# A change to a kernel

A Trainium2 kernel in raw Bass. Each change is traced through the code before it is run; then its result is given, and at the end why.

## The inputs

From the reference program:

~~~python
kernel_name = 'mk_macaron_d1_jaxref_r4_b8b996'
~~~

The reference program's inputs, by name, type and shape:

~~~text
L0_attn_x: float32 [2, 2048, 256]
L0_attn_in_proj_w: float32 [1024, 256]
L0_attn_conv_w: float32 [512, 1, 4]
L0_attn_conv_b: float32 [512]
L0_attn_x_proj_w: float32 [272, 512]
L0_attn_dt_proj_w: float32 [128, 16]
L0_attn_dt_proj_b: float32 [128]
L0_attn_A_log: float32 [128]
L0_attn_D: float32 [512]
L0_attn_C_proj_w: float32 [512, 128]
L0_attn_out_proj_w: float32 [256, 512]
L0_ffn_w_gate: int32 [768, 256]
L0_ffn_w_up: int32 [768, 256]
L0_ffn_w_down: int32 [256, 768]
~~~

## The kernel

This version passes the check below. Parts that the changes do not touch are left out, as marked.

~~~python
from contextlib import ExitStack
import concourse.bass as bass
from concourse import mybir
P = 128
B, L, D = 2, 2048, 256
TILE = 512
NB = TILE // P
STEPS = L // TILE
KD = D // P
HID = 768
HC = HID // P
INNER = 512
IC = INNER // P
N = 128
RANK = 16
TAPS = 4
# ... lines 17 to 20 left out
F32, F16, BF16, I32 = mybir.dt.float32, mybir.dt.float16, mybir.dt.bfloat16, mybir.dt.int32
U32 = mybir.dt.uint32
ALU = mybir.AluOpType
ACT = mybir.ActivationFunctionType
AX = mybir.AxisListType
RING = 4
# ... lines 27 to 29 left out
def has(part, h):
    return {"A": -1 <= h <= LAST - 2, "B": 0 <= h <= LAST - 1, "C": 1 <= h <= LAST}[part]
def tensor_order(h):
# ... lines 33 to 39 stand in the diff
        steps = [("ix", "B"), ("turn", "C"), ("iz", "B"), ("gu0", "C"), ("gu1", "C"), ("gu2", "C"),
                 ("xp", "B"), ("turn", "A"), ("down", "C"), ("gu0", "A"), ("gu1", "A"), ("gu2", "A"),
                 ("cp", "B"), ("down", "A")]
    steps += [("out0", "B"), ("out1", "B"), ("turn", "Bnext"), ("out2", "B")]
    return [(what, part, h) for what, part in steps if has("A" if part == "Bnext" else part, h)]
# ... lines 45 to 51 stand in the diff
        number[family, part, h] = count[family]
        count[family] += n
        return number[family, part, h]
    for what, part, h in (step for at in range(-1, LAST + 1) for step in tensor_order(at)):
        if what == "turn":
            take("turn", part, h)
        elif what in ("down", "out0"):
            take("token", part, h)
# ... lines 60 to 66 stand in the diff
            if what == "gu0":
                take("ffn", part, h)
            at = take("ring", what + part, h, 4)
# ... lines 70 to 75 left out
        elif what in ("ix", "iz", "cp"):
# ... lines 77 to 80 left out
NUMBER, READER = plan()
# ... lines 82 to 90 left out
    def has(self, part):
        return has(part, self.h)
    def at(self, first, family):
        return first + PER_LOOP[family] * self.i
    def number(self, family, part, more=0, back=0):
        return self.at(NUMBER[family, part, self.h - back] + more, family)
    def index(self, more=0):
        return self.at(self.h + more, "half")
    def tile(self, part):
        return (self.h + 1) // 2 - (part == "C") + self.i
    def chunk(self, part, c, up=0):
        return f"gu{c // 2}{part}", 2 * (c % 2) + up
    def bank(self, key, n):
        at = NUMBER["ring", key, self.h] + n
        return at % RING, at // RING + 1 + PER_LOOP["ring"] // RING * self.i
    def before(self, key, n):
        at = NUMBER["ring", key, self.h] + n - RING
# ... lines 108 to 111 left out
def wait(eng, sem, value):
    if not isinstance(value, int) or value > 0:
        eng.wait_ge(sem, value)
def macaron(nc, x, in_w, conv_w, conv_b, xp_w, dt_w, dt_b, a_log, d_skip, c_w, out_w, wg, wu, wd, out):
    with ExitStack() as ctx:
        def sb(name, shape, dt=F32):
            return ctx.enter_context(nc.sbuf_tensor(name, shape, dt))
        def psum(name):
            return ctx.enter_context(nc.psum_tensor(name, [P, 512], F32))
        def sem(name):
            return ctx.enter_context(nc.semaphore(name))
# ... lines 123 to 129 stand in the diff
        HL = [sb(f"hl{s}", [P, HC, TILE], F16) for s in S2]
        XI = [sb(f"xi{s}", [P, IC, TILE + 4]) for s in S2]
        XC = [sb(f"xc{s}", [P, IC, TILE]) for s in S2]
        SZ = [sb(f"sz{s}", [P, IC, TILE]) for s in S2]
# ... lines 134 to 139 stand in the diff
        DL = sb("dl", [P, TILE])
        DA = sb("da", [P, TILE])
        EX = sb("ex", [P, TILE])
# ... lines 143 to 146 left out
        ST, MV, MN, VO, VI, VE, RS = ({k: sb(f"{name}_{k}", [P, NB, *w]) for k in ("A", "Bnext", "C")}
# ... lines 148 to 150 left out
        IDN = sb("idn", [P, P])
        WG2, WG3, WU2, WU3 = (sb(n, [P, KD, HID], BF16) for n in ("wg2", "wg3", "wu2", "wu3"))
        WD2, WD3 = (sb(n, [P, HC, D], BF16) for n in ("wd2", "wd3"))
        WG = sb("wg", [P, KD, HID], BF16)
        WU = sb("wu", [P, KD, HID], BF16)
# ... lines 156 to 163 stand in the diff
        CB = sb("cb", [P, IC])
        DS = sb("ds", [P, IC])
        DTB = sb("dtb", [P, 1])
        AL = sb("al", [P, 1])
        A = sb("a", [P, 1])
        NM = sb("nm", [P, 1], I32)
        IA = sb("ia", [P, 1])
# ... lines 171 to 173 left out
        WMX = sb("wmx", [P, 2 * HC + KD])
# ... lines 175 to 181 left out
        HSC = sb("hsc", [P, HC])
        HSM = sb("hsm", [P, HC])
        HSI = sb("hsi", [P, HC])
# ... lines 185 to 190 stand in the diff
        NGI = HH[0][:, :, :].bitcast(I32).rearrange("p c (u f) -> p (c u) f", f=D)
        NUI = HL[0][:, :, :].bitcast(I32).rearrange("p c (u f) -> p (c u) f", f=D)
        NDI = HH[1][:, :, :].bitcast(I32).rearrange("p c t -> p (c t)").rearrange("p (a h) -> p a h", h=HID)
        NG = SZ[0][:, 0:3, :].rearrange("p c (u f) -> p (c u) f", f=D)
        NU = SZ[1][:, 0:3, :].rearrange("p c (u f) -> p (c u) f", f=D)
        ND = YU[0][:, 0:3, :].rearrange("p c t -> p (c t)").rearrange("p (a h) -> p a h", h=HID)
# ... lines 197 to 202 stand in the diff
        tp = [psum(f"tp{j}") for j in range(KD)]
        dp = [psum(f"dp{j}") for j in range(2)]
        ld_x = [sem(f"ld_x{s}") for s in S2]
        ld = {n: sem("ld_" + n) for n in ("d", "i", "x", "c", "o", "dt", "small")}
        ld_g, ld_u = ([sem(f"ld_{w}{j}") for j in range(HC // 2)] for w in "gu")
        st_y = [sem(f"st_y{s}") for s in S2]
        idn_zero, idn_ready = sem("idn_zero"), sem("idn_ready")
        cast_g, cast_u, cast_d = sem("cast_g"), sem("cast_u"), sem("cast_d")
        wmx_ready, over_ready, over_full, flag_ready = (
            sem(n) for n in ("wmx_ready", "over_ready", "over_full", "flag_ready"))
        w_dve, w_act = sem("w_dve"), sem("w_act")
# ... lines 214 to 219 stand in the diff
        const_ready = sem("const_ready")
        zeroed = sem("zeroed")
        res_done = sem("res_done")
        ln_step, rs_ready = sem("ln_step"), sem("rs_ready")
        negh_ready = sem("negh_ready")
        xn_ready = sem("xn_ready")
        t_full = [sem(f"t_full{j}") for j in range(KD)]
        t_hi = [sem(f"t_hi{j}") for j in range(KD)]
        t_lo = [sem(f"t_lo{j}") for j in range(KD)]
        q_full = [sem(f"q_full{j}") for j in range(RING)]
# ... lines 230 to 235 stand in the diff
        ssm_step, hs_ready, carried = sem("ssm_step"), sem("hs_ready"), sem("carried")
        def xrows(s, t):
            return x[s, bass.ds(t * TILE, TILE), :].rearrange("(b p) d -> p b d", p=P)
# ... lines 239 to 242 left out
        def _(sp):
            sp.dma_start(XPRE[0][:, :, :], xrows(0, 0)).then_inc(ld_x[0], 16)
            for j in range(HC // 2):
                sp.dma_start(NGI[:, 2 * j:2 * j + 2, :], wg[2 * P * j:2 * P * (j + 1), :]
                             .rearrange("(c p) f -> p c f", p=P)).then_inc(ld_g[j], 16)
            sp.dma_start(NDI, wd.rearrange("(a p) h -> p a h", p=P)).then_inc(ld["d"], 16)
            sp.dma_start(XPRE[1][:, :, :], xrows(1, 0)).then_inc(ld_x[1], 16)
            sp.dma_start(NI, in_w.rearrange("(c p) f -> p c f", p=P)).then_inc(ld["i"], 16)
            sp.dma_start(NX, xp_w[RANK:RANK + N, :]).then_inc(ld["x"], 16)
            sp.dma_start(XPD[:, :], xp_w[0:RANK, :]).then_inc(ld["dt"], 16)
            sp.dma_start(DTN[:, :], dt_w).then_inc(ld["dt"], 16)
# ... lines 254 to 263 left out
                    sp.dma_start(XPRE[g.f][:, :, :], xrows(g.f, g.tile("A"))).then_inc(ld_x[g.f], 16)
# ... lines 265 to 268 left out
                        sp.dma_start(orows(g.f, g.tile("C"))[:, blocks, :], X[g.f][:, blocks, :])\
# ... lines 270 to 278 left out
        def _(pool):
            pool.memset(IDN[:, :], 0.0).then_inc(idn_zero, 1)
# ... lines 281 to 284 left out
            def root(g, k):
                pool.wait_ge(ln_step, 4 * g.number("turn", k) + 4)
                pool.tensor_tensor(RS[k][:, :], VE[k][:, :], NEGH[:, 0:NB], ALU.pow).then_inc(rs_ready, 1)
            pool.wait_ge(negh_ready, 1)
            root(Half(-1), "A")
            pool.wait_ge(ld["d"], 16)
            pool.tensor_copy(ND, NDI).then_inc(cast_d, 1)
            root(Half(0), "A")
            def hidden_low(g, k, chunks=range(HC)):
                for c in chunks:
                    pool.wait_ge(hh_ready, HC * g.number("ffn", k) + c + 1)
# ... lines 296 to 301 stand in the diff
                    pool.wait_ge(yu_half, IC * g.index() + m + 1)
# ... lines 303 to 316 stand in the diff
                if g.has("A"):
                    root(g, "Bnext")
            half(Half(-1))
# ... lines 320 to 325 left out
        @block.scalar
        def _(act):
            for j in range(HC // 2):
# ... lines 329 to 346 stand in the diff
                        act.activation(WD[:, 2 * j + 1, :], bank[:, D:2 * D], ACT.Copy,
                                       scale=HSI[:, 2 * j + 1:2 * j + 2]).then_inc(w_act, 1)
# ... lines 349 to 366 stand in the diff
                    act.activation(XH[g.f][:, kc, :], tp[kc][:, :], ACT.Copy, scale=XS).then_inc(t_hi[kc], 1)
            def hidden(g, k, chunks=range(HC + 1)):
                first = HC * NUMBER["ffn", k, g.h]
                for c in chunks:
                    n = HC * g.number("ffn", k) + c
                    if c < HC:
                        bank, uses = g.bank(*g.chunk(k, c))
                        act.wait_ge(q_full[bank], uses)
                        wait(act, h_ready, n - 1)
                        act.activation(SG[:, (first + c) % 2, :], q[bank][:, :], ACT.Silu, scale=QUANT / XS)\
                            .then_inc(sg_ready, 1)
                    if c > 0:
                        act.wait_ge(h_ready, n)
                        act.activation(HH[g.f][:, c - 1, :], H[:, (first + c - 1) % 3, :], ACT.Copy)\
                            .then_inc(hh_ready, 1)
            def conv_in(g):
                wait(act, xi_free, g.index(-1))
                for m in range(IC):
                    bank, uses = g.bank("ixB", m)
# ... lines 386 to 391 stand in the diff
                    bank, uses = g.bank("izB", m)
                    act.wait_ge(q_full[bank], uses)
                    act.activation(SZ[g.b][:, m, :], q[bank][:, :], ACT.Silu,
# ... lines 395 to 401 stand in the diff
                act.wait_ge(ssm_step, SSM_STEPS * g.index() + 1)
                act.activation(EX[:, :], DL[:, :], ACT.Relu, bias=NSM[:, 0:1], scale=NA[:, 0:1])\
                    .then_inc(ex_ready, 1)
                act.wait_ge(ex_ready, 2 * g.index() + 1)
                act.activation(EX[:, :], EX[:, :], ACT.Exp, scale=-1.0).then_inc(ex_ready, 1)
                bank, uses = g.bank("xpB", 1)
                act.wait_ge(q_full[bank], uses)
                act.activation(BM[:, :], q[bank][:, :], ACT.Copy, scale=IA[:, 0:1]).then_inc(bm_ready, 1)
            def half(g):
                if g.has("B"):
                    conv_in(g)
                if g.has("C"):
# ... lines 414 to 425 stand in the diff
                    hidden(g, "A")
                if g.has("A"):
                    norm_hi(g, "Bnext")
            fills("early")
            def scale_rows(blocks):
                act.wait_ge(rows_ready, 1)
                for c in blocks:
                    act.activation(NIS[:, c, :], NI[:, c, :], ACT.Copy, scale=RSC[:, c:c + 1]).then_inc(in_scaled, 1)
# ... lines 434 to 437 left out
            hidden(Half(-1), "A", (4,))
            scale_rows(range(2, 4))
            hidden(Half(-1), "A", (5,))
# ... lines 441 to 449 stand in the diff
            with act.Fori(0, LOOPS) as i:
                half(Half(1, i))
                half(Half(2, i))
# ... lines 453 to 455 left out
        def _(dve):
# ... lines 457 to 459 left out
            def stats(g, k, blocks):
                if k == "A":
                    dve.wait_ge(ld_x[g.f], 16 * g.tile("A") + 16)
                else:
                    before = g.number("token", "A") if k == "Bnext" else g.number("token", "B", back=1)
                    dve.wait_ge(res_done, 2 * before + 1 + (blocks[0] > 0))
                src = XPRE[g.f] if k == "A" else X[g.f]
                for b in blocks:
                    ins = dve.bn_stats(ST[k][:, b, :], src[:, b, :])
                if blocks[-1] == NB - 1:
                    ins.then_inc(ln_step, 1)
            def variance(g, k):
# ... lines 472 to 475 left out
                dve.tensor_tensor(MV[k][:, :, 2], ST[k][:, :, 2], ST[k][:, :, 5], ALU.add).then_inc(ln_step, 1)
# ... lines 477 to 482 left out
                dve.wait_ge(ln_step, at + 3)
                dve.tensor_tensor(VE[k][:, :], VO[k][:, :], VI[k][:, :], ALU.add).then_inc(ln_step, 1)
            def normalize(g, k):
# ... lines 486 to 492 stand in the diff
            def norm_lo(g, k):
                for kc in range(KD):
                    dve.wait_ge(t_hi[kc], g.number("turn", k, 1))
                    dve.scalar_tensor_tensor(out=XL[g.f][:, kc, :], in0=tp[kc][:, :], scalar=XS,
                                             in1=XH[g.f][:, kc, :], op0=ALU.mult, op1=ALU.subtract)\
                        .then_inc(t_lo[kc], 1)
            def hidden(g, k, chunks):
                for c in chunks:
                    n = HC * g.number("ffn", k) + c
                    first = HC * NUMBER["ffn", k, g.h] + c
                    bank, uses = g.bank(*g.chunk(k, c, 1))
                    dve.wait_ge(q_full[bank], uses)
                    dve.wait_ge(sg_ready, n + 1)
                    wait(dve, hl_ready, n - 2)
                    dve.scalar_tensor_tensor(out=H[:, first % 3, :], in0=SG[:, first % 2, :],
                                             scalar=HSM[:, c:c + 1], in1=q[bank][:, :],
                                             op0=ALU.mult, op1=ALU.mult).then_inc(h_ready, 1)
            def residual(g, k, j, back=0):
                s = g.b if k == "B" else g.f
                if back:
                    s = g.f
                if k == "A":
                    wait(dve, st_y[s], 32 * g.tile("A"))
                dve.wait_ge(d_full[j], g.number("token", k, 1, back))
                src = XPRE[s] if k == "A" else X[s]
                dve.scalar_tensor_tensor(
                    out=X[s][:, 2 * j:2 * j + 2, :], in0=dp[j][:, :].rearrange("p (b d) -> p b d", d=D),
                    scalar=1.0 if k == "B" else 0.5 * QUANT, in1=src[:, 2 * j:2 * j + 2, :],
                    op0=ALU.mult, op1=ALU.add).then_inc(res_done, 1)
# ... lines 522 to 585 left out
            def chain(ins):
                step[0] += 1
                ins.then_inc(small, 1)
                dve.wait_ge(small, step[0])
            def power_of_two(tile):
                chain(dve.tensor_scalar(tile.bitcast(U32), tile.bitcast(U32), 0x7F800000, None, ALU.bitwise_and))
# ... lines 592 to 611 left out
            def row_scales():
# ... lines 613 to 619 left out
                dve.tensor_scalar(RIV[:, :], RIV[:, :], 1.0 / XS, None, ALU.mult).then_inc(rows_ready, 1)
            def decay_rate():
                dve.wait_ge(ld["small"], 80)
                chain(dve.tensor_scalar(ER[:, :], AL[:, :], 87.0, -87.0, ALU.min, ALU.max))
                chain(dve.tensor_scalar(EK[:, :], ER[:, :], 1.4426950408889634, 1.5 * 2.0 ** 23, ALU.mult, ALU.add))
                chain(dve.tensor_scalar(EK[:, :], EK[:, :], -1.5 * 2.0 ** 23, None, ALU.add))
                chain(dve.scalar_tensor_tensor(out=ER[:, :], in0=EK[:, :], scalar=-0.693359375, in1=ER[:, :],
                                               op0=ALU.mult, op1=ALU.add))
                chain(dve.scalar_tensor_tensor(out=ER[:, :], in0=EK[:, :], scalar=2.12194440e-4, in1=ER[:, :],
                                               op0=ALU.mult, op1=ALU.add))
                chain(dve.tensor_scalar(EY[:, :], ER[:, :], 1.0 / 5040, 1.0 / 720, ALU.mult, ALU.add))
                for term in (120, 24, 6, 2, 1, 1):
                    chain(dve.tensor_scalar(EY[:, :], EY[:, :], ER[:, 0:1], 1.0 / term, ALU.mult, ALU.add))
                chain(dve.tensor_scalar(E2[:, :], EK[:, :], 2.0 ** 23, 127 * 2.0 ** 23, ALU.mult, ALU.add))
                chain(dve.tensor_tensor(NA[:, :], EY[:, :], E2[:, :].bitcast(F32), ALU.mult))
                chain(dve.tensor_scalar(A[:, :], NA[:, :], -1.0, None, ALU.mult))
                chain(dve.tensor_scalar(NM[:, :], NA[:, :], 1e-8, None, ALU.is_le))
# ... lines 637 to 643 stand in the diff
                    cols = slice(512 * (j % 2), 512 * (j % 2 + 1))
# ... lines 645 to 650 stand in the diff
                        n = PARTS.index((w, j))
                        w1, w2, w3 = {"g": (WG, WG2, WG3), "u": (WU, WU2, WU3), "d": (WD, WD2, WD3)}[w]
                        dve.wait_ge(parts_full, n + 1)
                        if w == "d":
                            w1, w2, w3 = (a[:, 2 * j:2 * j + 2, :] for a in (w1, w2, w3))
                            rest = SER[:, :].rearrange("p (k h) -> p k h", k=2)
                            for c in range(2):
                                ins = dve.scalar_tensor_tensor(
# ... lines 659 to 661 left out
                        else:
                            w1, w2, w3 = (a[:, :, 2 * P * j:2 * P * (j + 1)] for a in (w1, w2, w3))
                            rest = SER[:, :].rearrange("p (k h) -> p k h", k=KD)
                            ins = dve.tensor_tensor(rest, tp[1][:, :].rearrange("p (k h) -> p k h", k=KD), w1,
                                                    ALU.subtract)
                        ins.then_inc(parts_read, 1)
# ... lines 668 to 670 left out
                        dve.tensor_tensor(w3, rest, w2, ALU.subtract).then_inc(parts_step, 1)
                        dve.wait_ge(parts_step, 2 * n + 2)
            first, second = Half(-1), Half(0)
# ... lines 674 to 687 stand in the diff
            hidden_scales()
            flag = flag_value(0)
            dve.wait_ge(w_act, HC)
# ... lines 691 to 695 left out
            normalize(second, "A")
            hidden(first, "A", (2,))
            row_scales()
# ... lines 699 to 721 stand in the diff
            hidden(second, "A", (1,))
            norm_lo(first, "Bnext")
            def half(g):
                front, rear = (0, 1), (2, 3)
                B, C, A = g.has("B"), g.has("C"), g.has("A")
                if C:
                    residual(g, "B", 1, back=1)
                    stats(g, "C", rear)
# ... lines 730 to 748 left out
                if g.h == 0:
                    hidden(g, "A", (2,))
                if B:
# ... lines 752 to 757 stand in the diff
                    stats(g, "A", front)
                if C:
                    hidden(g, "C", (4,))
# ... lines 761 to 812 left out
        def _(pe):
            pe.wait_ge(idn_ready, 1)
            def turn(dst, src, ident=None):
                return pe.transpose(dst, src, IDN[:, :] if ident is None else ident)
            readers = {"sg": sg_ready, "h": h_ready, "bm": bm_ready, "pc": pc_ready, "ix": xi_ready,
                       "iz": sz_ready, "cp": yu_half, "w_act": w_act, "w_dve": w_dve}
            def turn_weights(bank, w, j):
                for n in range(4):
                    a, b = n // 2, n % 2
                    src = {"g": lambda: NG[:, 2 * j + b, P * a:P * (a + 1)],
# ... lines 823 to 836 stand in the diff
                    at = NUMBER["ring", when, -1] + n
                    if at >= RING:
# ... lines 839 to 850 stand in the diff
            def count_over(n):
                pe.wait_ge(over_ready, 2 * n + 1)
                pe.matmul(dp[0][0:1, GUD[n]], ONE[:, 0:1], OVER[:, GUD[n]], start=True, stop=True)\
# ... lines 854 to 857 left out
            def further_parts(flag, weights):
                pe.wait_ge(t_lo[1], 2 if weights[0][0] == "d" else 1)
                with pe.If(flag > 0):
                    for w, j in weights:
# ... lines 862 to 864 left out
                        turn_weights(tp[1], w, j).then_inc(parts_full, 1)
                    pe.wait_ge(parts_step, 2 * PARTS.index(weights[-1]) + 2)
            def turn_norm(g, k):
                for kc in range(KD):
                    wait(pe, t_lo[kc], g.number("turn", k))
                for b in range(NB):
# ... lines 871 to 877 stand in the diff
                n = g.number("turn", k, 1, back)
                return {kc: (t_hi[kc], n) for kc in range(KD)} | {low + kc: (t_lo[kc], n) for kc in range(KD)}
            def accumulate(out, terms, more=(), over=None, waits={}):
                for at, (w, a) in enumerate(terms):
                    if at in waits:
                        pe.wait_ge(*waits[at])
# ... lines 884 to 887 left out
                    ins = pe.matmul(out, w, a, start=(at == 0), stop=(at == len(terms) - 1))
                return ins
            def product(g, key, n, terms, more=(), waits={}):
                who, count = g.before(key, n)
                if who:
                    pe.wait_ge(readers[who], count)
                bank = g.bank(key, n)[0]
                accumulate(q[bank][:, :], terms, more, flag, waits).then_inc(q_full[bank], 1)
            def gate_up(g, k, chunks):
                for c in chunks:
                    for up, (w1, w2, w3) in enumerate(((WG, WG2, WG3), (WU, WU2, WU3))):
# ... lines 899 to 901 left out
                        product(g, *g.chunk(k, c, up), terms((w1, XH), (w1, XL)),
                                terms((w2, XH), (w3, XH), (w2, XL)),
                                waits=split_waits(g, k, KD) if c == up == 0 else {})
            def in_proj(g, z):
                for m in range(IC):
                    col = slice(INNER * z + P * m, INNER * z + P * (m + 1))
                    product(g, "izB" if z else "ixB", m,
                            [(w[:, kc, col], part[g.b][:, kc, :])
# ... lines 910 to 918 stand in the diff
                    product(g, "cpB", m, [(WC[:, P * m:P * (m + 1)], HS[g.b][:, :])])
            def onto_tokens(g, k, j, terms, more=(), blocks=(0, 1), waits={}):
                if blocks[0] == 0:
                    wait(pe, res_done, 2 * g.number("token", k) + j - 1)
                for b in blocks:
                    tok = slice(P * (2 * j + b), P * (2 * j + b + 1))
                    ins = accumulate(dp[j][:, D * b:D * (b + 1)], *([(a[:, c, tok], w[:, c, :]) for a, c, w in some]
                                                                    for some in (terms, more)),
                                     over=flag_down, waits=waits if j == b == 0 else {})
                if blocks[-1] == 1:
                    ins.then_inc(d_full[j], 1)
            def down(g, k):
                n = HC * g.number("ffn", k)
                waits = {c: (hh_ready, n + c + 1) for c in range(HC)} | \
# ... lines 933 to 940 left out
            def run(steps, this):
                for what, part, h in steps:
                    g = this if h == this.h else Half(h)
                    if what == "fill":
                        fills(part)
                    elif what == "turn":
                        turn_norm(g, part)
                    elif what[:2] == "gu":
                        gate_up(g, part, (2 * int(what[2]), 2 * int(what[2]) + 1))
                    elif what == "down":
                        down(g, part)
                    elif what == "ix":
                        in_proj(g, 0)
                    elif what == "iz":
                        in_proj(g, 1)
                    elif what == "xp":
                        x_proj(g)
                    elif what == "cp":
                        c_proj(g)
                    elif what == "out0":
                        out_proj(g, 0, (0, 1))
                    else:
                        out_proj(g, 1, (int(what[-1]) - 1,))
            def half(g):
                run(tensor_order(g.h), g)
            steps, first = tensor_order(-1), Half(-1)
            products = steps.index(("gu0", "A", -1))
            down_weights = steps.index(("fill", "middle", -1))
            run(steps[:products], first)
            count_over(0)
# ... lines 971 to 980 stand in the diff
                half(Half(1, i))
                half(Half(2, i))
            half(Half(LAST - 1))
            half(Half(LAST))
# ... lines 985 to 1006 left out
~~~

## The check

Each version is built for the chip and then run in the instruction-level simulator with its race detector on. The run must end, and the outputs must be finite and agree with the reference within bounds. A version can fail by a data race, a semaphore race, a deadlock, NaN or inf, wrong values, a read of memory that it has not written, or a refusal by the build. The simulator fills memory that was never written with NaN and refuses most reads of bytes that still belong to an earlier tile.

## Change 1, to the kernel above

~~~diff
--- before.py
+++ after.py
@@ -33,7 +33,7 @@
     if h == -1:
         return [("fill", "early", -1), ("turn", "A", -1), ("gu0", "A", -1), ("gu1", "A", -1),
                 ("turn", "A", 0), ("gu2", "A", -1), ("fill", "middle", -1), ("down", "A", -1),
-                ("gu0", "A", 0), ("fill", "late", -1), ("turn", "Bnext", -1)]
+                ("fill", "late", -1), ("gu0", "A", 0), ("turn", "Bnext", -1)]
     if h == 0:
         steps = [("ix", "B"), ("iz", "B"), ("gu1", "A"), ("gu2", "A"), ("xp", "B"), ("down", "A"), ("cp", "B")]
     else:
@@ -45,7 +45,7 @@
 PARTS = [(w, j) for w in "gud" for j in range(HC // 2)]
 FILLS = {"early": [(w, j) for j in range(HC // 2) for w in "gu"],
          "middle": [("d", j) for j in range(HC // 2)] + [("i", j) for j in range(4)],
-         "late": [("x", 0), ("dt", 0), ("c", 0), ("o", 0), ("o", 1)]}
+         "late": [("dt", 0), ("x", 0), ("c", 0), ("o", 0), ("o", 1), ("t", 0)]}
 def plan():
     number, reader, count = {}, {}, dict.fromkeys(("turn", "ffn", "token", "ring", "w_dve", "w_act"), 0)
     def take(family, part, h, n=1):
@@ -60,7 +60,7 @@
         elif what == "fill":
             at = take("ring", part, h, len(FILLS[part]))
             for n, (w, _) in enumerate(FILLS[part]):
-                last = "w_dve" if w == "i" else "w_act"
+                last = "w_dve" if w in "ixt" else "w_act"
                 count[last] += 1
                 reader[at + n] = (last, count[last])
         elif what[:2] == "gu":
@@ -123,7 +123,6 @@
         S2 = range(B)
         X = [sb(f"x{s}", [P, NB, D]) for s in S2]
         XPRE = [sb(f"xpre{s}", [P, NB, D]) for s in S2]
-        XN = [sb(f"xn{s}", [P, NB, D]) for s in S2]
         XH = [sb(f"xh{s}", [P, KD, TILE], F16) for s in S2]
         XL = [sb(f"xl{s}", [P, KD, TILE], F16) for s in S2]
         HH = [sb(f"hh{s}", [P, HC, TILE], F16) for s in S2]
@@ -134,6 +133,9 @@
         YU = [sb(f"yu{s}", [P, IC, TILE]) for s in S2]
         HS = [sb(f"hs{s}", [P, TILE]) for s in S2]
         CARRY = sb("carry", [P, B])
+        XN = sb("xn", [P, NB, D])
+        XCH = sb("xch", [P, IC, TILE], F16)
+        XCL = sb("xcl", [P, IC, TILE], F16)
         SG = sb("sg", [P, 2, TILE])
         H = sb("h", [P, 3, TILE])
         SP = sb("sp", [P, TILE])
@@ -156,8 +158,8 @@
         WD = sb("wd", [P, HC, D], BF16)
         WIH = sb("wih", [P, KD, 2 * INNER], F16)
         WIL = sb("wil", [P, KD, 2 * INNER], F16)
-        WXB = sb("wxb", [P, IC, N])
-        WXD = sb("wxd", [P, IC, N])
+        WXH = [sb(f"wxh{n}", [P, IC, N], F16) for n in range(2)]
+        WXL = [sb(f"wxl{n}", [P, IC, N], F16) for n in range(2)]
         WC = sb("wc", [P, INNER])
         WO = sb("wo", [P, IC, D])
         CW = sb("cw", [P, IC, TAPS])
@@ -185,6 +187,14 @@
         RMX = sb("rmx", [P, 2 * IC])
         RSC = sb("rsc", [P, 2 * IC])
         RIV = sb("riv", [P, 2 * IC])
+        XSC = sb("xsc", [P, 1])
+        CBA = sb("cba", [P, IC])
+        XCB = sb("xcb", [P, IC])
+        XM = sb("xm", [P, 1])
+        XMB = sb("xmb", [P, P])
+        XRM = sb("xrm", [P, 2])
+        XRS = sb("xrs", [P, 2])
+        XRI = sb("xri", [P, 2])
         DTN = sb("dtn", [P, RANK])
         XPD = sb("xpd", [RANK, INNER])
         DTT = sb("dtt", [RANK, N])
@@ -197,6 +207,8 @@
         NI = XC[0][:, :, :].rearrange("p c (u f) -> p (c u) f", f=D)
         NIS = XC[1][:, :, :].rearrange("p c (u f) -> p (c u) f", f=D)
         NX = YU[1][:, 0, :]
+        NXS = YU[0][:, 3, :]
+        NTS = SZ[0][:, 3, :]
         NC = YU[1][:, 1, :].rearrange("p (m n) -> p m n", n=N)
         NO = YU[1][:, 2:4, :]
         q = [psum(f"q{j}") for j in range(RING)]
@@ -214,6 +226,8 @@
         parts_full, parts_read, parts_step = sem("parts_full"), sem("parts_read"), sem("parts_step")
         rows_ready, in_scaled = sem("rows_ready"), sem("in_scaled")
         w_hi = sem("w_hi")
+        xm_ready, xm_full, xrow_ready, x_scaled, t_scaled = (
+            sem(n) for n in ("xm_ready", "xm_full", "xrow_ready", "x_scaled", "t_scaled"))
         dt_turned = sem("dt_turned")
         dtt_ready = sem("dtt_ready")
         small = sem("small")
@@ -230,6 +244,7 @@
         d_full = [sem(f"d_full{j}") for j in range(2)]
         sg_ready, h_ready, hh_ready, hl_ready = sem("sg_ready"), sem("h_ready"), sem("hh_ready"), sem("hl_ready")
         xi_ready, xi_free, conv_step = sem("xi_ready"), sem("xi_free"), sem("conv_step")
+        xch_ready, xcl_ready = sem("xch_ready"), sem("xcl_ready")
         sz_ready, yu_half, yu_ready = sem("sz_ready"), sem("yu_half"), sem("yu_ready")
         pc_ready, ep_ready, sp_ready = sem("pc_ready"), sem("ep_ready"), sem("sp_ready")
         ex_ready, bm_ready = sem("ex_ready"), sem("bm_ready")
@@ -296,6 +311,11 @@
                     j = (HC * NUMBER["ffn", k, g.h] + c) % 3
                     pool.tensor_tensor(HL[g.f][:, c, :], H[:, j, :], HH[g.f][:, c, :], ALU.subtract)\
                         .then_inc(hl_ready, 1)
+            def conv_low(g, chunks):
+                for m in chunks:
+                    pool.wait_ge(xch_ready, IC * g.index() + m + 1)
+                    pool.tensor_tensor(XCL[:, m, :], XC[g.b][:, m, :], XCH[:, m, :], ALU.subtract)\
+                        .then_inc(xcl_ready, 1)
             def gate_y(g):
                 for m in range(IC):
                     pool.wait_ge(sz_ready, IC * g.index() + m + 1)
@@ -303,14 +323,27 @@
                     pool.tensor_tensor(YU[g.b][:, m, :], YU[g.b][:, m, :], SZ[g.b][:, m, :], ALU.mult)\
                         .then_inc(yu_ready, 1)
             def half(g):
+                if g.h == 0:
+                    conv_low(g, (0, 1, 2))
+                    hidden_low(g, "A", (0, 1))
+                    conv_low(g, (3,))
+                    hidden_low(g, "A", range(2, HC))
                 if g.has("C"):
                     root(g, "C")
-                    hidden_low(g, "C", range(HC - 2))
+                    if g.has("B"):
+                        conv_low(g, (0, 1))
+                    hidden_low(g, "C", (0,))
+                    if g.has("B"):
+                        conv_low(g, (2,))
+                    hidden_low(g, "C", (1, 2))
+                    if g.has("B"):
+                        conv_low(g, (3,))
+                    hidden_low(g, "C", (3,))
                 if g.has("A") and g.h > 0:
                     root(g, "A")
                 if g.has("C"):
                     hidden_low(g, "C", range(HC - 2, HC))
-                if g.has("A"):
+                if g.has("A") and g.h != 0:
                     hidden_low(g, "A")
                 if g.has("B"):
                     gate_y(g)
@@ -329,18 +362,23 @@
                 act.dma_start(NUI[:, 2 * j:2 * j + 2, :], wu[2 * P * j:2 * P * (j + 1), :]
                               .rearrange("(c p) f -> p c f", p=P)).then_inc(ld_u[j], 16)
             for j in range(HC // 2):
-                act.wait_ge(ld_g[j], 16)
-                act.activation(NG[:, 2 * j:2 * j + 2, :], NGI[:, 2 * j:2 * j + 2, :], ACT.Copy).then_inc(cast_g, 1)
+                for nat, ints, load, cast in ((NG, NGI, ld_g, cast_g), (NU, NUI, ld_u, cast_u)):
+                    act.wait_ge(load[j], 16)
+                    act.activation(nat[:, 2 * j:2 * j + 2, :], ints[:, 2 * j:2 * j + 2, :], ACT.Copy).then_inc(cast, 1)
             def filled(when, n):
                 at = NUMBER["ring", when, -1] + n
                 act.wait_ge(q_full[at % RING], at // RING + 1)
                 return q[at % RING]
             def fills(when):
+                if when == "late":
+                    act.wait_ge(dt_turned, 1)
+                    act.activation(DTT[:, :], tp[0][0:RANK, 0:N], ACT.Copy).then_inc(dtt_ready, 1)
                 for n, (w, j) in enumerate(FILLS[when]):
-                    bank = q[(NUMBER["ring", when, -1] + n) % RING] if w == "dt" else filled(when, n)
+                    bank = filled(when, n)
                     pair = bank[:, :].rearrange("p (k h) -> p k h", k=2)
                     if w in "gu":
-                        act.activation((WG if w == "g" else WU)[:, :, 2 * P * j:2 * P * (j + 1)], pair, ACT.Copy).then_inc(w_act, 1)
+                        act.activation((WG if w == "g" else WU)[:, :, 2 * P * j:2 * P * (j + 1)], pair, ACT.Copy)\
+                            .then_inc(w_act, 1)
                     elif w == "d":
                         act.wait_ge(const_ready, 1)
                         act.activation(WD[:, 2 * j, :], bank[:, 0:D], ACT.Copy, scale=HSI[:, 2 * j:2 * j + 1])
@@ -349,18 +387,16 @@
                     elif w == "i":
                         act.activation(WIH[:, j // 2, 512 * (j % 2):512 * (j % 2 + 1)], bank[:, :], ACT.Copy)\
                             .then_inc(w_hi, 1)
-                    elif w == "o":
-                        act.activation(WO[:, 2 * j:2 * j + 2, :], pair, ACT.Copy).then_inc(w_act, 1)
+                    elif w == "dt":
+                        act.wait_ge(xrow_ready, 2)
+                        act.activation(NTS, bank[:, :], ACT.Copy, scale=XRS[:, 1:2]).then_inc(w_act, 1)
+                    elif w in "xt":
+                        act.activation(WXH[int(w == "t")][:, :, :].rearrange("p k n -> p (k n)"), bank[:, :], ACT.Copy)\
+                            .then_inc(w_hi, 1)
                     elif w == "c":
                         act.activation(WC[:, :], bank[:, :], ACT.Copy).then_inc(w_act, 1)
                     else:
-                        if w == "dt":
-                            act.wait_ge(dt_turned, 1)
-                            act.activation(DTT[:, :], tp[0][0:RANK, 0:N], ACT.Copy).then_inc(dtt_ready, 1)
-                            bank = filled(when, n)
-                        dst = WXB if w == "x" else WXD
-                        act.activation(dst[:, :, :].rearrange("p k n -> p (k n)"), bank[:, :], ACT.Copy)\
-                            .then_inc(w_act, 1)
+                        act.activation(WO[:, 2 * j:2 * j + 2, :], pair, ACT.Copy).then_inc(w_act, 1)
             def norm_hi(g, k):
                 for kc in range(KD):
                     act.wait_ge(t_full[kc], g.number("turn", k) + 1)
@@ -386,6 +422,10 @@
                     act.wait_ge(q_full[bank], uses)
                     act.activation(XI[g.b][:, m, TAPS - 1:TAPS - 1 + TILE], q[bank][:, :], ACT.Copy,
                                    scale=RIV[:, m:m + 1]).then_inc(xi_ready, 1)
+            def conv_high(g, chunks):
+                for m in chunks:
+                    act.wait_ge(conv_step, TAPS * (IC * g.index() + m + 1))
+                    act.activation(XCH[:, m, :], XC[g.b][:, m, :], ACT.Copy).then_inc(xch_ready, 1)
             def silu_z(g):
                 wait(act, yu_ready, IC * g.index(-1))
                 for m in range(IC):
@@ -395,7 +435,7 @@
                                    scale=RIV[:, IC + m:IC + m + 1]).then_inc(sz_ready, 1)
             def softplus(g):
                 act.wait_ge(pc_ready, g.index(1))
-                act.activation(SP[:, :], SP[:, :], ACT.Exp).then_inc(ep_ready, 1)
+                act.activation(SP[:, :], SP[:, :], ACT.Exp, scale=XRI[:, 1:2]).then_inc(ep_ready, 1)
                 act.wait_ge(ep_ready, g.index(1))
                 act.activation(SP[:, :], SP[:, :], ACT.Ln, bias=ONE[:, 0:1]).then_inc(sp_ready, 1)
             def decay(g):
@@ -414,12 +454,28 @@
                     norm_hi(g, "C")
                 if g.has("B"):
                     silu_z(g)
+                if g.has("B"):
+                    conv_high(g, (0,))
+                if g.h == 0:
+                    conv_high(g, (1, 2))
+                    hidden(g, "A", (2,))
+                    conv_high(g, (3,))
+                    hidden(g, "A", range(3, HC + 1))
                 if g.has("C"):
-                    hidden(g, "C")
-                if g.h == 0:
-                    hidden(g, "A", range(2, HC + 1))
+                    hidden(g, "C", (0,))
+                    if g.has("B"):
+                        conv_high(g, (1,))
+                    hidden(g, "C", (1,))
+                    if g.has("B"):
+                        conv_high(g, (2,))
+                    hidden(g, "C", (2, 3))
+                    if g.has("B"):
+                        conv_high(g, (3,))
+                    hidden(g, "C", (4, 5, 6))
                 if g.has("B"):
                     softplus(g)
+                    if g.h == 0:
+                        act.wait_ge(const_ready, 2)
                     decay(g)
                 if g.has("A") and g.h > 0:
                     norm_hi(g, "A")
@@ -441,9 +497,10 @@
             scale_rows(range(4, 8))
             hidden(Half(-1), "A", (6,))
             fills("middle")
+            act.wait_ge(xrow_ready, 1)
+            act.activation(NXS, NX, ACT.Copy, scale=XRS[:, 0:1]).then_inc(x_scaled, 1)
+            fills("late")
             hidden(Half(0), "A", (0, 1))
-            fills("late")
-            act.wait_ge(const_ready, 2)
             act.wait_ge(zeroed, 2)
             norm_hi(Half(-1), "Bnext")
             half(Half(0))
@@ -486,7 +543,7 @@
                 src = XPRE[g.f] if k == "A" else X[g.f]
                 dve.wait_ge(rs_ready, g.number("turn", k, 1))
                 for b in range(NB):
-                    ins = dve.tensor_scalar(XN[g.f][:, b, :], src[:, b, :], MN[k][:, b:b + 1],
+                    ins = dve.tensor_scalar(XN[:, b, :], src[:, b, :], MN[k][:, b:b + 1],
                                             RS[k][:, b:b + 1], ALU.subtract, ALU.mult)
                     if b % 2:
                         ins.then_inc(xn_ready, 1)
@@ -637,7 +694,9 @@
                 chain(dve.tensor_copy(IA[:, :], A[:, :]))
                 dve.wait_ge(zeroed, 2)
                 chain(dve.copy_predicated(IA[:, :], NM[:, :], ONE[:, :]))
-                dve.reciprocal(IA[:, :], IA[:, :]).then_inc(const_ready, 1)
+                chain(dve.reciprocal(IA[:, :], IA[:, :]))
+                dve.tensor_tensor(IA[:, :], IA[:, :], XRI[:, 0:1], ALU.mult).then_inc(const_ready, 1)
+                dve.wait_ge(const_ready, 2)
             def in_proj_low():
                 for j in range(4):
                     at = NUMBER["ring", "middle", -1] + FILLS["middle"].index(("i", j))
@@ -645,6 +704,51 @@
                     dve.wait_ge(w_hi, j + 1)
                     dve.tensor_tensor(WIL[:, j // 2, cols], q[at % RING][:, :], WIH[:, j // 2, cols], ALU.subtract)\
                         .then_inc(w_dve, 1)
+            def x_proj_low(n):
+                at = NUMBER["ring", "late", -1] + FILLS["late"].index(("xt"[n], 0))
+                dve.wait_ge(w_hi, IC + n + 1)
+                high, low = (w[n][:, :, :].rearrange("p k n -> p (k n)") for w in (WXH, WXL))
+                dve.tensor_tensor(low, q[at % RING][:, :], high, ALU.subtract).then_inc(w_dve, 1)
+            def conv_scale():
+                dve.wait_ge(ld["small"], 80)
+                chain(dve.tensor_reduce(XCB[:, :], CW[:, :, :], AX.X, ALU.add, apply_absolute_value=True))
+                chain(dve.scalar_tensor_tensor(out=XCB[:, :], in0=XCB[:, :], scalar=float(D), in1=RMX[:, 0:IC],
+                                               op0=ALU.mult, op1=ALU.mult))
+                chain(dve.tensor_scalar(CBA[:, :], CB[:, :], -1.0, None, ALU.mult))
+                chain(dve.tensor_tensor(CBA[:, :], CBA[:, :], CB[:, :], ALU.max))
+                chain(dve.tensor_tensor(XCB[:, :], XCB[:, :], CBA[:, :], ALU.add))
+                chain(dve.tensor_reduce(XM[:, :], XCB[:, :], AX.X, ALU.max))
+                dve.tensor_scalar(XMB[:, :], IDN[:, :], 0.0, XM[:, 0:1], ALU.mult, ALU.add).then_inc(xm_ready, 1)
+                dve.wait_ge(xm_full, 1)
+                chain(dve.tensor_reduce(XSC[:, :], dp[1][:, 0:P], AX.X, ALU.max))
+                chain(dve.tensor_scalar(XSC[:, :], XSC[:, :], 1e-12, None, ALU.max))
+                chain(dve.reciprocal(XSC[:, :], XSC[:, :]))
+                chain(dve.tensor_scalar(XSC[:, :], XSC[:, :], 0.99 * 2.0 ** 15, None, ALU.mult))
+                power_of_two(XSC[:, :])
+                chain(dve.reciprocal(XM[:, :], XSC[:, :]))
+                dve.tensor_scalar(CW[:, :, :], CW[:, :, :], XSC[:, 0:1], None, ALU.mult)
+                dve.tensor_scalar(CB[:, :], CB[:, :], XSC[:, 0:1], None, ALU.mult)
+                chain(dve.tensor_scalar(DS[:, :], DS[:, :], XM[:, 0:1], None, ALU.mult))
+            def x_proj_scale(n):
+                if n == 0:
+                    dve.wait_ge(ld["x"], 16)
+                    rows = NX
+                else:
+                    at = NUMBER["ring", "late", -1] + FILLS["late"].index(("dt", 0))
+                    dve.wait_ge(q_full[at % RING], at // RING + 1)
+                    rows = q[at % RING][:, :]
+                at, to, back = (a[:, n:n + 1] for a in (XRM, XRS, XRI))
+                chain(dve.tensor_reduce(at, rows, AX.X, ALU.max, apply_absolute_value=True))
+                chain(dve.tensor_scalar(at, at, 1e-12, None, ALU.max))
+                chain(dve.reciprocal(to, at))
+                chain(dve.tensor_scalar(to, to, 512.0, None, ALU.mult))
+                dve.tensor_scalar(to.bitcast(U32), to.bitcast(U32), 0x7F800000, None, ALU.bitwise_and)\
+                    .then_inc(xrow_ready, 1)
+                dve.wait_ge(xrow_ready, n + 1)
+                chain(dve.tensor_tensor(at, to, XSC[:, :], ALU.mult))
+                if n == 1:
+                    chain(dve.tensor_tensor(DTB[:, :], DTB[:, :], at, ALU.mult))
+                chain(dve.reciprocal(back, at))
             def further_parts(flag, weights):
                 with dve.If(flag > 0):
                     for w, j in weights:
@@ -674,14 +778,13 @@
             stats(first, "A", range(NB))
             variance(first, "A")
             for j in range(HC // 2):
-                if j == HC // 2 - 1:
+                if j == 1:
                     normalize(first, "A")
-                dve.wait_ge(ld_u[j], 16)
-                dve.tensor_copy(NU[:, 2 * j:2 * j + 2, :], NUI[:, 2 * j:2 * j + 2, :]).then_inc(cast_u, 1)
-            for j in range(HC // 2):
-                dve.wait_ge(ld_g[j], 16)
-            dve.tensor_reduce(WMX[:, 0:HC], NGI, AX.X, ALU.max, apply_absolute_value=True)
-            dve.tensor_reduce(WMX[:, HC:2 * HC], NUI, AX.X, ALU.max, apply_absolute_value=True).then_inc(wmx_ready, 1)
+                for nat, load, rows in ((NGI, ld_g, WMX[:, 0:HC]), (NUI, ld_u, WMX[:, HC:2 * HC])):
+                    dve.wait_ge(load[j], 16)
+                    ins = dve.tensor_reduce(rows[:, 2 * j:2 * j + 2], nat[:, 2 * j:2 * j + 2, :], AX.X, ALU.max,
+                                            apply_absolute_value=True)
+            ins.then_inc(wmx_ready, 1)
             over(0)
             norm_lo(first, "A")
             weight_flag(0)
@@ -699,23 +802,25 @@
             hidden(first, "A", (3,))
             norm_lo(second, "A")
             hidden(first, "A", (4,))
+            hidden(first, "A", (5,))
             dve.wait_ge(ld["d"], 16)
             dve.tensor_reduce(WMX[:, 2 * HC:], NDI, AX.X, ALU.max, apply_absolute_value=True).then_inc(wmx_ready, 1)
-            hidden(first, "A", (5,))
             over(1)
+            in_proj_low()
             weight_flag(1)
-            in_proj_low()
             flag = flag_value(1)
             dve.wait_ge(w_act, HC + HC // 2)
             further_parts(flag, [p for p in PARTS if p[0] == "d"])
+            conv_scale()
+            x_proj_scale(0)
+            x_proj_scale(1)
             for s in S2:
                 dve.memset(XI[s][:, :, 0:TAPS - 1], 0.0).then_inc(zeroed, 1)
             dve.wait_ge(zeroed, 4)
-            decay_rate()
-            dve.wait_ge(const_ready, 2)
             for j in range(2):
                 residual(first, "A", j)
                 stats(first, "Bnext", (2 * j, 2 * j + 1))
+                x_proj_low(j)
             variance(first, "Bnext")
             hidden(second, "A", (0,))
             normalize(first, "Bnext")
@@ -752,6 +857,7 @@
                     conv(g, 3, (1, 0))
                 if g.h == 0:
                     hidden(g, "A", (3, 4, 5))
+                    decay_rate()
                 if C:
                     hidden(g, "C", (3,))
                 if A and g.h > 0:
@@ -823,14 +929,19 @@
                            "u": lambda: NU[:, 2 * j + b, P * a:P * (a + 1)],
                            "d": lambda: ND[:, b, P * (2 * j + a):P * (2 * j + a + 1)],
                            "i": lambda: NIS[:, 4 * (j % 2) + n, P * (j // 2):P * (j // 2 + 1)],
-                           "x": lambda: NX[:, P * n:P * (n + 1)],
+                           "x": lambda: NXS[:, P * n:P * (n + 1)],
+                           "t": lambda: NTS[:, P * n:P * (n + 1)],
                            "c": lambda: NC[:, n, :],
                            "o": lambda: NO[:, b, P * (2 * j + a):P * (2 * j + a + 1)]}[w]()
                     ins = turn(bank[:, P * n:P * (n + 1)], src)
                 return ins
             def fills(when):
-                loaded = {"d": (cast_d, 1), "i": (in_scaled, 2 * IC), "x": (ld["x"], 16), "dt": (ld["dt"], 32),
-                          "c": (ld["c"], 16), "o": (ld["o"], 16), "g": (cast_g, 0), "u": (cast_u, 0)}
+                loaded = {"d": (cast_d, 1), "i": (in_scaled, 2 * IC), "x": (x_scaled, 1), "dt": (dtt_ready, 1),
+                          "t": (w_act, HC + HC // 2 + 1), "c": (ld["c"], 16), "o": (ld["o"], 16), "g": (cast_g, 0), "u": (cast_u, 0)}
+                if when == "late":
+                    pe.wait_ge(ld["dt"], 32)
+                    pe.wait_ge(t_lo[0], 2)
+                    turn(tp[0][0:RANK, 0:N], DTN[:, :]).then_inc(dt_turned, 1)
                 for n, (w, j) in enumerate(FILLS[when]):
                     ready, count = loaded[w]
                     pe.wait_ge(ready, count or j + 1)
@@ -839,12 +950,7 @@
                         who, count = READER[at - RING]
                         pe.wait_ge(readers[who], count)
                     if w == "dt":
-                        pe.wait_ge(t_lo[0], 2)
-                        turn(tp[0][0:RANK, 0:N], DTN[:, :]).then_inc(dt_turned, 1)
-                        pe.wait_ge(dtt_ready, 1)
-                        for b in range(IC):
-                            ins = pe.matmul(q[at % RING][:, P * b:P * (b + 1)], XPD[:, P * b:P * (b + 1)],
-                                            DTT[:, :], start=True, stop=True)
+                        ins = pe.matmul(q[at % RING][:, :], DTT[:, :], XPD[:, :], start=True, stop=True)
                     else:
                         ins = turn_weights(q[at % RING], w, j)
                     ins.then_inc(q_full[at % RING], 1)
@@ -871,7 +977,7 @@
                     if b % 2 == 0:
                         pe.wait_ge(xn_ready, 2 * g.number("turn", k) + b // 2 + 1)
                     for kc in range(KD):
-                        ins = turn(tp[kc][:, P * b:P * (b + 1)], XN[g.f][:, b, P * kc:P * (kc + 1)])
+                        ins = turn(tp[kc][:, P * b:P * (b + 1)], XN[:, b, P * kc:P * (kc + 1)])
                         if b == NB - 1:
                             ins.then_inc(t_full[kc], 1)
             def split_waits(g, k, low, back=0):
@@ -910,9 +1016,12 @@
                              for w, part in ((WIH, XH), (WIL, XH), (WIH, XL)) for kc in range(KD)],
                             waits=split_waits(g, "Bnext", 2 * KD, back=1) if not z and m == 0 else {})
             def x_proj(g):
-                pe.wait_ge(conv_step, TAPS * IC * g.index(1))
-                for n, w in enumerate((WXD, WXB)):
-                    product(g, "xpB", n, [(w[:, m, :], XC[g.b][:, m, :]) for m in range(IC)])
+                ready = {3 * m + 2 * low: ((xch_ready, xcl_ready)[low], IC * g.index() + m + 1)
+                         for m in range(IC) for low in range(2)}
+                for n in range(2):
+                    product(g, "xpB", n, [(w[1 - n][:, m, :], part[:, m, :]) for m in range(IC)
+                                          for w, part in ((WXH, XCH), (WXL, XCH), (WXH, XCL))],
+                            waits={} if n else ready)
             def c_proj(g):
                 pe.wait_ge(hs_ready, g.index(1))
                 for m in range(IC):
@@ -971,10 +1080,12 @@
             flag = flag_value(0)
             further_parts(flag, [p for p in PARTS if p[0] != "d"])
             run(steps[products:down_weights], first)
+            fills("middle")
             count_over(1)
-            fills("middle")
             flag_down = flag_value(1)
             further_parts(flag_down, [p for p in PARTS if p[0] == "d"])
+            pe.wait_ge(xm_ready, 1)
+            pe.matmul(dp[1][:, 0:P], XMB[:, :], IDN[:, :], start=True, stop=True).then_inc(xm_full, 1)
             run(steps[down_weights + 1:], first)
             half(Half(0))
             with pe.Fori(0, LOOPS) as i:
~~~

### Trace

1. The hunks, in order.
- `tensor_order(-1)`: the late fill moves ahead of `gu0` of half 0.
- `FILLS["late"]`: dt, x, c, o, o, t. The reader of x and t becomes `w_dve`.
- `XN` becomes one buffer. `XCH`, `XCL`, the fp16 pairs `WXH`/`WXL` and small scale tiles are new. `NXS` is `YU[0][:,3]`, `NTS` is `SZ[0][:,3]`.
- Semaphores `xm_ready`, `xm_full`, `xrow_ready`, `x_scaled`, `t_scaled`, `xch_ready`, `xcl_ready` are new.
- Pool gains `conv_low`. ACT casts `NU` too, and gains `conv_high`, `NXS` and a new late fill.
- DVE reduces weights per load, moves `in_proj_low` ahead of `weight_flag(1)`, gains `conv_scale`, `x_proj_scale` and `x_proj_low`, and runs `decay_rate` in half 0.
- PE: `fills("middle")` goes before `count_over(1)`. A matmul into `dp[1][:, 0:P]` is new. The dt fill is one matmul, and `x_proj` uses three terms per chunk.

2. Ring counts. Early gives `w_act` 1..6. Middle gives `w_act` 7..9 and `w_dve` 1..4. Late gives dt `w_act` 10, x `w_dve` 5, c 11, o 12 and 13, t `w_dve` 6. The string "dt" is not a substring of "ixt", so dt stays with `w_act`. `"t": (w_act, HC + HC // 2 + 1)` is 10, exactly the increment on the `NTS` write. `w_hi` reaches 4 in middle, 5 at x and 6 at t. `x_proj_low(n)` waits for `IC + n + 1`, which is 5 and 6. The counts agree.

3. Single `XN`: can `normalize(second, "A")` overwrite rows that PE still reads for half -1? On DVE `norm_lo(first, "A")` comes earlier and waits `t_hi[kc]`, which ACT raises after `t_full[kc]`, which PE raises on the last block's transpose. That is ordered. `norm_lo(second, "A")` likewise precedes `normalize(first, "Bnext")`, and `norm_lo(first, "Bnext")` ends the preamble. In a later half C, A and Bnext all used `XN[g.f]`, one buffer, already. The crossing from one half to the next depends partly on DVE lines left out.

4. Startup casts. `NUI` overlays `HL[0]` and ACT now reads it. Pool writes `HL[0]` only after `hh_ready`, which ACT raises after its casts, and `h_ready` follows the DVE reductions. `NGI`/`HH[0]` is closed the same way. The last `tensor_reduce` carries `wmx_ready` for the six slices, all on DVE's in-order queue.

5. Does the startup deadlock? DVE `in_proj_low` needs `w_hi` 1..4. ACT gives those from the middle fill, which needs PE's `i` transposes, which need `in_scaled` 8, raised by ACT before `hidden(Half(-1), "A", (6,))`. PE runs the middle fill before `count_over(1)`, and `over(1)` has already been issued by DVE. Then PE waits `xm_ready`, raised in `conv_scale` after the `w_act` 9 wait. That is reached, and `xm_full` releases DVE.
In the late fill, PE transposes `DTN`, ACT sets `dtt_ready` after `NXS` (needs `xrow_ready` 1), and dt is produced. DVE's `x_proj_scale(1)` gives `xrow_ready` 2 and ACT writes `NTS`. The fifth fill waits `w_act` 10. The sixth waits `w_dve` 5 from `x_proj_low(0)`, which sits behind `residual(first, "A", 0)`. That residual needs `d_full[0]` 1, raised by `down`, which PE issued before the late fill. No cycle appears.

6. The new use of `dp[1]`. PE:
`pe.matmul(dp[1][:, 0:P], XMB[:, :], IDN[:, :], start=True, stop=True).then_inc(xm_full, 1)`.
DVE:
`dve.wait_ge(xm_full, 1)` and `chain(dve.tensor_reduce(XSC[:, :], dp[1][:, 0:P], AX.X, ALU.max))`.
The write-to-read side is ordered. What orders the read before the next write to `dp[1]`?

7. PE's next call is `run(steps[down_weights + 1:], first)`, whose first step is `("down", "A", -1)`. `onto_tokens` starts with `wait(pe, res_done, 2 * g.number("token", k) + j - 1)`. The token number of (A, -1) is 0, the first taken, so j = 0 gives -1 and j = 1 gives 0. `wait` skips both, since it acts only on `value > 0`. The remaining waits are `hh_ready` 1..6 and `hl_ready` for chunks 0..5. Those come from ACT's `hidden(Half(-1), ...)`, issued before `fills("middle")`, and from Pool behind it. They rest on DVE's `h_ready` up to `hidden(first, "A", (5,))`, all earlier in DVE order than `conv_scale`.

8. Could another path carry DVE's progress to PE? `chain` increments `small`, on which only DVE is seen to wait. `xrow_ready` reaches ACT and then PE as `x_scaled`, but PE waits on that in the late fill, after `down`. `flag_down = flag_value(1)` and `further_parts` stand before the new matmul. Part of `down`'s body is left out, but it is unchanged code and cannot name the new semaphores. The older post-read DVE signals such as `res_done` are waited only as computed above.

9. So `accumulate(dp[1][:, D * b:D * (b + 1)], ...)` for b = 0 writes columns 0..255 of `dp[1]`, over columns 0..127 that DVE reads. The first half's work into `dp[0]` only puts time between them. The Trainium skill's PSUM page says that PE writing while VectorE reads one bank and quadrant is a collision, and asks for a semaphore guard by bank. PE's own queue order says nothing about DVE's read. By contrast the old use of `dp[0]` by `count_over` is followed by the flag that PE reads after DVE has consumed the count.

10. Remaining places. For `XCH`/`XCL` reuse, ACT's `decay` waited for `q_full` of `xpB` 1 in the previous half, the last PE read of both, and Pool follows `xch_ready`. `x_proj` waits at terms 3m for `XCH` and 3m+2 for `XCL`, matching the term order. The second product follows on PE. `XRI` is written in the preamble, before DVE's `decay_rate`. ACT waits `const_ready` 2 before `decay` in half 0. `XMB` is written from `IDN`, whose readiness reached DVE through the transposes. All these are fp32/fp16 SBUF operands, and Pool touches no PSUM.

11. The arithmetic scales, ring counts and startup order hold up. What stands open is the write-after-read on PSUM bank `dp[1]` between DVE's `tensor_reduce` in `conv_scale` and PE's `down` of half -1. The absence of ordering is the same on every schedule, so the race detector is expected to report it first, even if the timing keeps the accesses apart. The small doubt is in the part of `down` left out.

Verdict before the run: it fails with a data race (chance of passing: 10 in 100).

### Result

The version failed with a data race.

~~~text
PsumBankConflict: PSUM bank conflict (core 0): PE WRITE(dp1) and the earlier DVE READ(dp1) both use PSUM bank 7, partitions 0-31, and nothing orders them: the earlier instruction is DVE instruction #82 and engine PE is only synchronized with DVE instructions through #81.
Prior Instruction I-1452 : DVE TensorReduce wait:S[xm_full]>=1 out=[dt.float32@xsc_set:[[1, 128], [1, 1]]] in=[dt.float32@dp1_set:[[512, 128], [1, 128]]] op=AluOpType.max axis=AxisListType.X  update:S[small]++1
Current Instruction I-3090 :  PE Matmult out=[dt.float32@dp1_set:[[512, 128], [1, 256]]] in=[dt.bfloat16@wd_set:[[1536, 128], [1, 256]], dt.float16@hh0_set+256:[[3072, 128], [1, 128]]] start_tensor_calc=True stop_tensor_calc=False tile_size=(128, 128) tile_position=(0, 0) 
~~~

## Trying a fix

Steps 6 to 9 found this fault. In the message, DVE instruction #82 is the `tensor_reduce` of `dp[1][:, 0:P]` that waits `xm_full`, and PE, synchronized only through #81, makes the `down` write I-3090 to bank 7. PE needs a signal of that read's completion.

~~~diff
--- before.py
+++ after.py
@@ -721,5 +721,6 @@
                 dve.tensor_scalar(XMB[:, :], IDN[:, :], 0.0, XM[:, 0:1], ALU.mult, ALU.add).then_inc(xm_ready, 1)
                 dve.wait_ge(xm_full, 1)
-                chain(dve.tensor_reduce(XSC[:, :], dp[1][:, 0:P], AX.X, ALU.max))
+                dve.tensor_reduce(XSC[:, :], dp[1][:, 0:P], AX.X, ALU.max).then_inc(xm_ready, 1)
+                dve.wait_ge(xm_ready, 2)
                 chain(dve.tensor_scalar(XSC[:, :], XSC[:, :], 1e-12, None, ALU.max))
                 chain(dve.reciprocal(XSC[:, :], XSC[:, :]))
@@ -1087,4 +1088,5 @@
             pe.wait_ge(xm_ready, 1)
             pe.matmul(dp[1][:, 0:P], XMB[:, :], IDN[:, :], start=True, stop=True).then_inc(xm_full, 1)
+            pe.wait_ge(xm_ready, 2)
             run(steps[down_weights + 1:], first)
             half(Half(0))
~~~

The reduce raises `xm_ready` to 2 on completion, and PE waits for that before `down`, so the bank's read precedes the write. The second increment follows `xm_full`, hence PE's wait for 1, so no semaphore race arises. DVE needs only the matmul already issued, so no cycle forms. DVE's own wait keeps the order that `chain` gave `XSC`. The remaining risk is a second fault in the new convolution or scale code, beside left-out lines. Chance of passing: 85 in 100.

The patched version passed the check.

The run confirms that PE's `pe.wait_ge(xm_ready, 2)` orders DVE's read of `dp[1]` before `down`. No second fault shows in this check, and the patched version was not run on a chip. The patch cures the fault and keeps the whole change. It gives up a possible overlap: the `dp[0]` products of `down` wait as well, although only the first write to `dp[1]` needs the wait.

## Why change 1 failed

The deciding rule is in the Trainium skill's PSUM page: guard by bank and quadrant. Before the change, the printed lines had no one-off read of `dp[1]` ahead of this `down`, so its skipped first-use wait was harmless. The page says that simultaneous access raises an error and gives wrong data, so a chip is exposed too. The `dp[0]` matmuls run between, so an actual overlap depends on timing (not run).

The trace in hindsight. The forecast was right. Steps 6 to 9 decided it, and they hold. Step 7's `hl_ready` waits, step 9's remark on the flag after `count_over`, and part of step 3 rested on left-out lines. Step 11 also clears the arithmetic scales, which no step worked through. The result settles the doubt about the hidden part of `down`: nothing there ordered PE after the read. The patched version keeps the startup order, the scales and the single `XN`, and it ran clean. That bears out those claims for this check with the added wait in place, though not each hunk alone.

To carry over. When a PSUM bank is borrowed for a one-off matmul read by another engine, evaluate the wait of the bank's next writer with real numbers; a first-use wait of 0 or less orders nothing after the borrowed read.
